# A change to a kernel

A Trainium2 kernel in raw Bass. Each change is traced through the code before it is run; then its result is given, and at the end why.

## The inputs

From the reference program:

~~~python
kernel_name = 'mk_gnn_preln_d2_gnn_r64_08cb88'
~~~

The reference program's inputs, by name, type and shape:

~~~text
x: float32 [10000, 512]
src: int32 [2500]
dst: int32 [2500]
edge_attr_20: float32 [2500, 20]
edge_attr_3: float32 [2500, 3]
edge_weight: float32 [2500]
L0_gnn_W_in2f_s: float32 [128, 128]
L0_gnn_W_in2f_v: float32 [128, 128]
L0_gnn_Wf1: float32 [20, 128]
L0_gnn_bf1: float32 [128]
L0_gnn_Wf2: float32 [128, 768]
L0_gnn_bf2: float32 [768]
L0_gnn_W1_s: float32 [256, 128]
L0_gnn_W1_v: float32 [256, 128]
L0_gnn_W2_s: float32 [128, 128]
L0_gnn_W2_v: float32 [128, 128]
L1_gnn_Wq: float32 [512, 512]
L1_gnn_bq: float32 [512]
L1_gnn_Wkv: float32 [1024, 512]
L1_gnn_bkv: float32 [1024]
L1_gnn_Wo: float32 [512, 512]
L1_gnn_bo: float32 [512]
~~~

## The kernel

This version passes the check below. Parts that the changes do not touch are left out, as marked.

~~~python
import math
import numpy as np
import concourse.bass as bass
from concourse import mybir
from contextlib import ExitStack
P = 128
N = 10000
E = 2500
D = 512
C = 128
H = 8
DH = D // H
NRBF = 20
NT = 20
EP = NT * P
G = P - 1
ROWS = EP + 1
KW = G * NT + 1
NHI = N // P + 1
Q = 4
NONE = N
NOROW = 30000
OFF = 20000
PEEL = 4
PEEL_A = 6
CH = 1024
FLAT = N * D // P
EPS = 1e-5
Y0 = 1.0 / math.sqrt(4.0 * math.pi)
Y1 = math.sqrt(3.0 / (4.0 * math.pi))
BIG = 3.0e38
H_SCALE = 2.0 ** 11
W_TOP = 2.0 ** 14
EXPONENT = 0x7F800000
ONE_OVER = 254 << 23
def wait(eng, sem, n):
    if isinstance(n, int) and n <= 0:
        return
    eng.wait_ge(sem, n)
def dma_count(t, b):
    return 8 * (t - b) + 16
def apart(eng, made, *values):
    for v in values:
        if not isinstance(v, int):
            eng.lower_val(v)
    eng.wait_ge(made, 8)
def real(t):
    return not isinstance(t, int) or 0 <= t < NT
def chunk_width(c):
    return FLAT - c * CH if isinstance(c, int) and c == 2 * NT - 1 else CH
def over_tiles(eng, lag, step, peel=PEEL):
    for tau in range(peel):
        step(tau, tau % 2)
    with eng.Fori(0, (NT - peel) // 2) as k:
        step(2 * k + peel, 0)
        step(2 * k + peel + 1, 1)
    for tau in range(NT, NT + lag):
        step(tau, tau % 2)
def gnn_kernel(nc, x, src_cols, edge_cols, f_t, rcut_cols, r_cols,
               w_s, w_v, wf1, bf1, wf2, bf2, w1s, w1v_t, w2s, w2v,
               wq, bq, wk, bk, wv, bv, wo, bo2, out,
               psort, skey, drec, table, x1c):
    f32 = mybir.dt.float32
    i32 = mybir.dt.int32
    bf16 = mybir.dt.bfloat16
    f16 = mybir.dt.float16
    MID = EP // 2
    ALU = mybir.AluOpType
    ACT = mybir.ActivationFunctionType
    AX = mybir.AxisListType
    RC, RF = 1.0 / math.sqrt(C), 1.0 / math.sqrt(2 * C)
    SC_A = Y0 * RC * RF
    SC_B = Y1 / math.sqrt(3.0) * RC * RF
    SC_C = Y1 * RC * RF * RC
    SC_D = Y0 * RC * RF * RC
    SC_S2 = RC
    SCALE = 1.0 / math.sqrt(DH)
    x_flat = x.rearrange("n d -> (n d)").rearrange("(p f) -> p f", p=P)
    out_flat = out.rearrange("n d -> (n d)").rearrange("(p f) -> p f", p=P)
    ctx = ExitStack()
    with ctx:
        def sb(name, shape, dt=f32):
            return ctx.enter_context(nc.sbuf_tensor(name, shape, dt))
        def pb(name, shape, dt=f32):
            return ctx.enter_context(nc.psum_tensor(name, shape, dt))
        def sem(name):
            return ctx.enter_context(nc.semaphore(name))
        def pair(name, shape, dt=f32):
            return [sb(f"{name}{b}", shape, dt) for b in range(2)]
        def sems(name):
            return [sem(f"{name}{b}") for b in range(2)]
        WT = sb("WT", [P, 4, EP])
        XO = sb("XO", [P, NT, D])
# ... lines 94 to 98 left out
        WA = sb("WA", [P, 4, 4, D])
        wq_sb, wk_sb, wv_sb, wo_sb = (WA[:, k] for k in range(4))
        early = WA[:, 3].rearrange("p k d -> p (k d)")
        w_s_sb, w_v_sb, w1v_t_sb, w1vt_b_sb, w2v_sb, wva, wvb = (early[:, k * C:(k + 1) * C] for k in range(7))
# ... lines 103 to 128 left out
        ident, upto, before = sb("ident", [P, P]), sb("upto", [P, P]), sb("before", [P, P])
# ... lines 130 to 143 left out
        M = pair("M", [P, 6, C])
        Pt = pair("Pt", [P, D])
        Dr = pair("Dr", [P, 3 * C])
        xg = pair("xg", [P, D])
        base = pair("base", [P, CH + 2 * H])
        qk, hs_o = sb("qk", [P, 2, D]), sb("hs_o", [P, 4, D])
        sz, se, sp = ([Dr[b][:, k * C:(k + 1) * C] for b in range(2)] for k in range(3))
# ... lines 151 to 199 left out
        spare = XO[:, 5:10, :].rearrange("p a d -> p (a d)")[:, 80:].bitcast(bf16)
        by_src = Sort("src", key_col_i[:, :], rank_s,
                      spare[:, EP:EP + NT * NHI].rearrange("p (t c) -> p t c", t=NT),
                      spare[:, 0:EP].rearrange("p (t c) -> p t c", t=NT),
                      free[0:NHI, 0:EP], key_row[0:NHI, :], M[0],
                      0, [hT[b][:, 0:Q * P // 2].bitcast(bf16) for b in range(2)], h)
        by_dst = Sort("dst", edge_i[:, :, 0], rank_d,
                      free[:, 2 * EP:2 * EP + NT * NHI // 2].bitcast(bf16).rearrange("p (t c) -> p t c", t=NT),
                      vw_f[:, :].bitcast(bf16).rearrange("p (t c) -> p t c", t=NT),
# ... lines 209 to 213 left out
        d_cols = sem("d_cols")
        d_wf, d_wl0, d_wl1 = sem("d_wf"), sem("d_wl0"), sem("d_wl1")
        d_init, d_bias = sem("d_init"), sem("d_bias")
        g_const = sem("g_const")
        v_const = sem("v_const")
        v_keys = sem("v_keys")
        v_unit, s_unit = sem("v_unit"), sem("s_unit")
        p_wv = sem("p_wv")
        p_pre, v_hid, s_soft, p_filt, s_filt, v_filt = (
            sem(n) for n in ("p_pre", "v_hid", "s_soft", "p_filt", "s_filt", "v_filt"))
        base_in, base_out, v_base, g_base = sems("base_in"), sems("base_out"), sem("v_base"), sem("g_base")
        a_x = sems("a_x")
        av_mom, as_std, av_nb, as_h, av_hd, ap_T, as_hT, ap_X, av_M, ap_O, as_D, as_S, av_P = (
# ... lines 227 to 232 left out
        b_x, b_P = sems("b_x"), sems("b_P")
        bv_mask, bv_carry, bp_cum, bp_st, bv_neg, bv_pos, bs_exp, bs_ln, bv_sp, bp_s2, bv_x1, bv_xo = (
            sem(n) for n in ("bv_mask", "bv_carry", "bp_cum", "bp_st", "bv_neg", "bv_pos", "bs_exp", "bs_ln",
                             "bv_sp", "bp_s2", "bv_x1", "bv_xo"))
        v_sorted = sem("v_sorted")
        b_x1c = sems("b_x1c")
# ... lines 239 to 243 left out
        (cv_stats, cv_mom, cs_std, cv_nb, cs_hd, cs_hs, cp_Td, cs_hTd, cv_hTd, cp_Ts, cs_hTs, cv_hTs,
         cp_q, cp_k, cp_v, cv_q, cv_k, cv_a, cp_aT, cs_aT, cv_fwd, cv_e, cp_E, cs_ex, cv_mask,
         cv_v, cv_carry, cv_vw, cp_cum, cv_den, cv_o, cp_oT, cs_oT, cp_y, cv_y, cg_y) = (
            sem("c_" + n) for n in (
                "stats mom std nb hd hs Td hTd_hi hTd_lo Ts hTs_hi hTs_lo q k v qs ks a aTp aTs fwd e E ex mask "
                "vs carry vw cum den o oTp oTs yp yv yg").split())
        def add_bias(eng, c, b, added):
            width = chunk_width(c)
            if not isinstance(c, int):
                apart(eng, g_const, dma_count(c, b))
            wait(eng, base_in[b], dma_count(c, b))
            k, w = max(width // D, 1), min(width, D)
            v = base[b][:, 0:width].rearrange("p (k d) -> p k d", k=k)
            eng.tensor_tensor(v, v, bo_rot[:, 0:w].unsqueeze(1).broadcast_to([P, k, w]), ALU.add)\
               .then_inc(added, 1)
        def high_rows(eng, s):
            for r in range(-(-NT // 8)):
                eng.wait_ge(s.p_turn, r + 1)
                w = min(8, NT - 8 * r) * P
                out, turned = s.hi_rows[:, 8 * P * r:8 * P * r + w], s.rows_bank[:, :].bitcast(bf16)[0:NHI, 0:w]
                if s is by_src:
                    eng.activation(out, turned, ACT.Copy).then_inc(s.s_turn, 1)
                else:
                    eng.tensor_copy(out, turned).then_inc(s.s_turn, 1)
        block = ctx.enter_context(nc.Block())
        @block.sync
        def _(sp_):
# ... lines 271 to 275 left out
            eng.dma_start(bf1_sb[:, :], bf1).then_inc(d_wf, 16)
            eng.dma_start(wf2_sb[:, :, :], wf2).then_inc(d_wf, 16)
            eng.dma_start(bf2_sb[:, :], bf2).then_inc(d_wf, 16)
            eng.dma_start(rcut[:, :], rcut_cols).then_inc(d_wl0, 16)
            eng.dma_start(r_sb[:, :, :], r_cols).then_inc(d_wl0, 16)
            for dst, src in ((w_s_sb, w_s), (w_v_sb, w_v), (w1v_t_sb, w1v_t[0]), (w1vt_b_sb, w1v_t[1]),
                             (w2s_sb, w2s), (w2v_sb, w2v)):
                eng.dma_start(dst[:, :], src).then_inc(d_wl0, 16)
            eng.dma_start(w1s_sb[:, :, :], w1s).then_inc(d_wl0, 16)
            eng.dma_start(bo_rot[:, :], bass.AP(bo2.tensor, 0, [[0, P // 8], [D // 8, 8], [1, D]]))\
               .then_inc(d_bias, 16)
            eng.wait_ge(g_const, 8)
            eng.dma_start(psort[0:1, :], zero_row[:, :]).then_inc(d_init, 16)
            eng.dma_start(skey[0:1, :], none_i[:, 0:1]).then_inc(d_init, 16)
            eng.dma_start(drec[0:1, :], none_i[:, :]).then_inc(d_init, 16)
            eng.dma_start(table.rearrange("(p f) one -> p (f one)", p=P), norow_i).then_inc(d_init, 16)
            for dst, src in ((bq_sb, bq), (bk_sb, bk), (bv_sb, bv), (bo_sb, bo2[:, 0:D])):
                eng.dma_start(dst[:, :], src.partition_broadcast(P)).then_inc(d_bias, 16)
            def sorted_columns(rows, w, s):
                with nc.allow_non_contiguous_dma(reason="columns of keys"):
                    for k, dst in enumerate((ko_i, kn_i)):
                        eng.dma_start(dst[:, :, 0:w], bass.AP(rows.tensor, w * k, [[w, P], [w * G, NT], [1, w]]))\
                           .then_inc(s, 16)
            def base_load(c, b):
                w = chunk_width(c)
                wait(eng, base_out[b], dma_count(c - 2, b))
                eng.dma_start(base[b][:, 0:w], x_flat[:, bass.ds(c * CH, w)]).then_inc(base_in[b], 16)
            def base_store(c, b, added, n):
                w = chunk_width(c)
                wait(eng, added, n)
                eng.dma_start(out_flat[:, bass.ds(c * CH, w)], base[b][:, 0:w]).then_inc(base_out[b], 16)
            def step_a(tau, b):
                if real(tau):
                    base_load(tau, b)
                if real(tau - 1):
                    base_store(tau - 1, 1 - b, v_base, tau)
                if isinstance(tau, int) and tau == 2:
                    eng.wait_ge(by_src.v_rank, NT // Q + 1)
                    eng.wait_ge(by_dst.v_rank, NT // Q + 1)
                    for dst, src in ((wq_sb, wq), (wk_sb, wk), (wv_sb, wv)):
                        eng.dma_start(dst, src).then_inc(d_wl1, 16)
                if isinstance(tau, int) and tau == PEEL_A + 5:
                    eng.wait_ge(g_skey, 16 * NT)
                    eng.wait_ge(v_hid, EP // D + 2)
                    eng.wait_ge(p_filt, 4 * EP // D)
                    sorted_columns(skey, 1, d_sk)
                    eng.dma_start(src_keys, bass.AP(skey.tensor, 0, [[0, P], [1, KW + 1]])).then_inc(d_sk, 16)
            over_tiles(eng, 2, step_a, PEEL_A + 6)
            for b in range(2):
                eng.wait_ge(a_scat[b], 8 * NT)
            def step_b(tau, b):
                if real(tau):
                    wait(eng, bp_st, tau - 1)
                    eng.dma_start(Pt[b][:, :], psort[bass.ds(G * tau, P), :]).then_inc(b_P[b], 16)
                if isinstance(tau, int) and tau == 1:
                    eng.wait_ge(v_sorted, 1)
                    for q in range(2):
                        eng.wait_ge(a_drec[q], 8 * NT)
                    sorted_columns(drec, 2, d_dk)
                    eng.dma_start(records,
                                  bass.AP(drec.tensor, 0, [[0, P], [1, 2 * (KW + 1)]])).then_inc(d_dk, 16)
                    eng.wait_ge(d_wl1, 48)
                    eng.dma_start(wo_sb, wo).then_inc(d_wl1, 16)
                if real(tau - 2):
                    base_load(tau - 2 + NT, b)
                    if not isinstance(tau, int) or tau > 2:
                        base_store(tau - 3 + NT, 1 - b, g_base, tau - 2)
                    wait(eng, bv_x1, tau - 1)
                    eng.dma_start(x1c[bass.ds(P * (tau - 2), P), :], XO[:, tau - 2, :]).then_inc(b_x1c[b], 16)
            over_tiles(eng, 2, step_b)
            base_store(2 * NT - 1, 1, g_base, NT)
            for b in range(2):
                eng.wait_ge(base_out[b], 16 * NT)
                eng.wait_ge(b_x1c[b], 8 * NT)
                eng.wait_ge(c_out[b], 8 * NT)
        @block.gpsimd
        def _(eng):
            eng.iota(dist[:, :], [[1, P]], base=0, channel_multiplier=-1,
                     allow_small_or_imprecise_dtypes=True).then_inc(g_const, 1)
            eng.memset(zero_row[:, :], 0.0).then_inc(g_const, 1)
            eng.memset(none_i[:, :], NONE).then_inc(g_const, 1)
            eng.memset(eps[:, :], EPS).then_inc(g_const, 1)
            eng.memset(half[:, :], 0.5).then_inc(g_const, 1)
            eng.memset(norow_i, NOROW).then_inc(g_const, 1)
            eng.iota(slot_i[:, :], [[P, NT]], base=0, channel_multiplier=1).then_inc(g_const, 1)
            eng.iota(lane[:, :], [[1, P]], base=0, channel_multiplier=0,
                     allow_small_or_imprecise_dtypes=True).then_inc(g_const, 1)
            def wait_apart(eng, s, n):
                if not isinstance(n, int):
                    apart(eng, g_const, n)
                wait(eng, s, n)
            def gather(dst, src, idx, rows, s):
                eng.indirect_dma_start(out=dst, out_offset=None, in_=src,
                                       in_offset=bass.IndirectOffsetOnAxis(ap=idx, axis=0),
                                       bounds_check=rows - 1, oob_is_err=False).then_inc(s, 16)
            def scatter(dst, idx, src, rows, s):
                eng.indirect_dma_start(out=dst, out_offset=bass.IndirectOffsetOnAxis(ap=idx, axis=0),
                                       in_=src, in_offset=None,
                                       bounds_check=rows - 1, oob_is_err=False).then_inc(s, 16)
            def pick(name, t, b, column, users):
                s = g_idx[name]
                for u_ in users:
                    wait_apart(eng, u_[b], dma_count(t - 2, b))
                eng.tensor_copy(idx[name][b][:, :], column[:, t] if len(column.shape) == 3
                                else column[:, bass.ds(t, 1)]).then_inc(s, 1)
                wait_apart(eng, s, t + 1)
                return idx[name][b][:, :]
            eng.wait_ge(v_keys, 1)
            for tau in range(2):
                gather(xg[tau][:, :], x, pick("xa", tau, tau, xidx, []), N, a_x[tau])
            eng.wait_ge(d_init, 64)
            for s in sorts:
                eng.wait_ge(s.v_rank, NT // Q + 1)
            def spread(tau, steps):
                if not isinstance(tau, int) or not 0 <= tau < steps:
                    return ()
                return range(NT * tau // steps, NT * (tau + 1) // steps)
            def step_a(tau, b):
                if real(tau) and not (isinstance(tau, int) and tau < 2):
                    wait_apart(eng, as_h, tau - 1)
                    gather(xg[b][:, :], x, pick("xa", tau, b, xidx, [a_x]), N, a_x[b])
                if real(tau - 5):
                    t = tau - 5
                    wait_apart(eng, av_P, t + 1)
                    wait_apart(eng, as_S, t + 1)
                    scatter(psort, pick("pa", t, 1 - b, rank_s, [a_scat]), Pt[1 - b][:, :], ROWS, a_scat[1 - b])
                if real(tau - 2):
                    scatter(drec, pick("ra", tau - 2, b, rank_d, [a_drec]),
                            pick("ea", tau - 2, b, edge_i, [a_drec]), ROWS, a_drec[b])
                for t in spread(tau - 2, PEEL_A + 2):
                    scatter(skey, rank_s[:, t:t + 1], key_col_i[:, t:t + 1], ROWS, g_skey)
            over_tiles(eng, 5, step_a, PEEL_A + 4)
            eng.wait_ge(d_bias, 80)
            eng.wait_ge(v_sorted, 1)
            def step_b(tau, b):
                if real(tau):
                    wait_apart(eng, bv_x1, tau - 1)
                    gather(xg[b][:, :], x, pick("xb", tau, b, sx_i, [b_x]), N, b_x[b])
                if real(tau - 2):
                    add_bias(eng, tau - 2 + NT, b, g_base)
                for t in spread(tau, PEEL_A + 2):
                    scatter(table, srow_i[:, t:t + 1], slot_i[:, t:t + 1], N, g_table)
            over_tiles(eng, 2, step_b, PEEL_A + 2)
            eng.wait_ge(v_sorted, 2)
            eng.wait_ge(g_table, 16 * NT)
            td, ts = (td0, td1), (ts0, ts1)
            def lookups(t, b):
                dst_rows = pick("xc", t, b, dx_i, [c_x, c_td])
                gather(xd[b][:, :], x, dst_rows, N, c_x[b])
                gather(td[b][:, :], table, dst_rows, N, c_td[b])
                gather(ts[b][:, :], table, pick("sc", t, b, ds_i, [c_ts]), N, c_ts[b])
            def updated(t, b):
                wait_apart(eng, c_x[b], dma_count(t, b))
                wait_apart(eng, c_td[b], dma_count(t, b))
                gather(xd[b][:, :], x1c, td[b][:, :], EP, c_xd[b])
                wait_apart(eng, c_ts[b], dma_count(t, b))
                gather(xg[b][:, :], x1c, ts[b][:, :], EP, c_xs[b])
            def step_c(tau, b):
                if real(tau - 1):
                    if isinstance(tau, int) and tau == 1:
                        for q in range(2):
                            eng.wait_ge(b_x1c[q], 8 * NT)
                    updated(tau - 1, 1 - b)
                if real(tau - 2):
                    t = tau - 2
                    wait_apart(eng, cv_y, t - 1)
                    wait_apart(eng, c_xd[b], dma_count(t, b))
                    eng.tensor_tensor(xb[b][:, :], xd[b][:, :], bo_sb[:, :], ALU.add).then_inc(cg_y, 1)
                if real(tau):
                    wait_apart(eng, cs_hs, tau - 1)
                    wait_apart(eng, cg_y, tau - 1)
                    lookups(tau, b)
                if isinstance(tau, int) and tau == 0:
                    for q in range(2):
                        eng.wait_ge(base_out[q], 16 * NT)
                        eng.memset(va[q][:, D:D + H], 1.0).then_inc(g_ones, 1)
                if real(tau - 4):
                    t = tau - 4
                    wait_apart(eng, cv_y, t + 1)
                    scatter(out, pick("oc", t, b, drow_i, [c_out]), y[b][:, :], N, c_out[b])
                if isinstance(tau, int) and 1 <= tau < PEEL:
                    if tau == 1:
                        eng.wait_ge(bv_xo, NT)
                    for t in range(NT):
                        if t % (PEEL - 1) == tau - 1:
                            scatter(out, srow_i[:, t:t + 1], XO[:, t, :], N, cg_src)
                    if tau == PEEL - 1:
                        eng.wait_ge(cg_src, 16 * NT)
            over_tiles(eng, 4, step_c)
            for b in range(2):
                eng.wait_ge(c_out[b], 8 * NT)
        @block.scalar
        def _(eng):
            eng.wait_ge(g_const, 8)
            def earlier(s, g):
                eng.wait_ge(s.p_hist, g + 1)
                w = Q if g < NT // Q - 1 else Q - 1
                last = eng.activation(s.earlier[:, (Q * g + 1) * P:(Q * g + 1 + w) * P],
                                      s.sums_bank[0:NHI, 0:w * P], ACT.Copy)
                if w < Q:
                    last = eng.activation(s.total, s.sums_bank[0:NHI, w * P:Q * P], ACT.Copy)
                last.then_inc(s.s_hist, 1)
            high_rows(eng, by_src)
            for g in range(NT // Q):
                for s in sorts:
                    earlier(s, g)
                if g == 0:
                    eng.wait_ge(v_hid, EP // D + 1)
                    eng.activation(fe[:, :], fe[:, :], ACT.Exp).then_inc(s_soft, 1)
                    eng.wait_ge(s_soft, 1)
                    eng.activation(fe[:, :], fe[:, :], ACT.Ln, bias=half[:, :], scale=0.5).then_inc(s_soft, 1)
            for c in range(EP // D):
                for k in (0, 2):
                    eng.wait_ge(p_filt, 4 * c + k + 1)
                    eng.activation(WT[:, k, c * D:(c + 1) * D], banks[4 + k][:, :], ACT.Identity,
                                   bias=bf2_sb[:, k:k + 1]).then_inc(s_filt, 1)
            eng.wait_ge(v_unit, 1)
            eng.activation(rn[:, :], rn2[:, :], ACT.Sqrt).then_inc(s_unit, 1)
            def step_a(tau, b):
                if isinstance(tau, int) and 3 <= tau < 6:
                    i, w = tau - 3, (wq_sb, wk_sb, wv_sb)[tau - 3]
                    eng.wait_ge(d_wl1, 48)
                    wait(eng, s_norm, i)
                    eng.activation(squares, w.rearrange("p k d -> p (k d)"), ACT.Square,
                                   accum_out=norm2[:, i:i + 1]).then_inc(s_norm, 1)
                if real(tau):
                    wait(eng, av_mom, 2 * (tau + 1))
                    eng.activation(std[b][:, 0:1], mv[b][:, 1:2], ACT.Sqrt, bias=eps[:, :]).then_inc(as_std, 1)
                    wait(eng, av_nb, 2 * (tau + 1))
                    wait(eng, ap_T, tau - 1)
                    eng.activation(h[b][:, :], xg[b][:, :], ACT.Relu, bias=nb[b][:, 0:1],
                                   scale=rstd[b][:, 0:1]).then_inc(as_h, 1)
                if real(tau - 1):
                    t, q = tau - 1, 1 - b
                    wait(eng, ap_T, t + 1)
                    wait(eng, ap_X, t - 1)
                    eng.activation(hT[q][:, 0:C], banks[1][:, 0:C], ACT.Copy)
                    eng.activation(hT[q][:, C:5 * C], banks[0][:, :], ACT.Copy).then_inc(as_hT, 1)
                if real(tau - 3):
                    t, q = tau - 3, 1 - b
                    apart(eng, g_const, t + 1, t - 1)
                    wait(eng, ap_O, t + 1)
                    wait(eng, av_P, t - 1)
                    eng.activation(Dr[q][:, :], banks[4][:, 0:3 * C], ACT.Copy,
                                   scale=rcut[:, bass.ds(t, 1)]).then_inc(as_D, 1)
                    apart(eng, g_const, dma_count(t - 2, q))
                    wait(eng, a_scat[q], dma_count(t - 2, q))
                    eng.activation(Pt[q][:, 0:C], banks[4][:, 3 * C:4 * C], ACT.Copy,
                                   scale=rcut[:, bass.ds(t, 1)]).then_inc(as_S, 1)
            over_tiles(eng, 3, step_a, PEEL_A)
            eng.wait_ge(p_norm, 1)
            eng.activation(norm[:, :], banks[7][:, 0:3], ACT.Sqrt).then_inc(s_norm, 1)
            eng.wait_ge(av_M, NT)
            eng.wait_ge(v_scale, 5)
            for i, w in enumerate((wq_sb, wk_sb, wv_sb)):
                eng.activation(w_parts[:, i, 0], w, ACT.Copy, scale=w_scale[:, i:i + 1]).then_inc(s_w, 1)
            def step_b(tau, b):
                if real(tau - 1):
                    t, q = tau - 1, 1 - b
                    wait(eng, bv_neg, t + 1)
                    eng.activation(se[q][:, :], se[q][:, :], ACT.Exp).then_inc(bs_exp, 1)
                    wait(eng, bs_exp, t + 1)
                    eng.activation(se[q][:, :], se[q][:, :], ACT.Ln, bias=half[:, :], scale=0.5)\
                       .then_inc(bs_ln, 1)
            over_tiles(eng, 2, step_b)
            def step_c(tau, b):
                if real(tau - 2):
# ... lines 543 to 566 left out
                if real(tau - 1):
                    t, q = tau - 1, 1 - b
                    wait(eng, cp_aT, t + 1)
                    wait(eng, cv_e, t - 1)
                    first = 0 if isinstance(t, int) and t == 0 else 1
                    eng.activation(aT[q][:, first:P], banks[5][0:H, first:P], ACT.Copy, scale=SCALE)\
                       .then_inc(cs_aT, 1)
            over_tiles(eng, 2, step_c)
        @block.tensor
        def _(eng):
# ... lines 577 to 582 left out
            def turn(s):
                eng.wait_ge(s.v_hot, 2)
                for r in range(-(-NT // 8)):
                    wait(eng, s.s_turn, r)
                    for t in range(8 * r, min(8 * r + 8, NT)):
                        last = eng.transpose(s.rows_bank[:, :].bitcast(bf16)[0:NHI, (t % 8) * P:(t % 8 + 1) * P],
                                             s.hi_hot[:, t, :], ident_b[:, :])
                    last.then_inc(s.p_turn, 1)
            def histogram(s, g):
                eng.wait_ge(s.v_hot, 3)
                wait(eng, s.s_hist, g)
                for j in range(Q):
                    o = s.sums_bank[0:NHI, j * P:(j + 1) * P]
                    for t in range(Q * g, Q * g + j + 1):
                        last = eng.matmul(o, s.hi_hot[:, t, :], s.lo_hot[:, t, :],
                                          start=(t == Q * g), stop=False)
                    last = eng.matmul(o, ident_h, s.earlier[:, Q * g * P:(Q * g + 1) * P], start=False, stop=True)
                last.then_inc(s.p_hist, 1)
            def starts(s):
                eng.wait_ge(s.v_first, 2)
                eng.wait_ge(v_const, 7)
                eng.matmul(s.sums_bank[0:NHI, P:P + 1], upto[0:NHI, 0:NHI], s.sum[:, :], start=True, stop=True)\
                   .then_inc(s.p_hist, 1)
            def same_high(s, r):
                wait(eng, s.v_same, r)
                eng.wait_ge(s.s_turn, -(-NT // 8))
                for t in range(Q * r, Q * r + Q):
                    rows = s.hi_rows[:, t * P:(t + 1) * P]
                    last = eng.matmul(s.rows_bank[:, (t % Q) * P:(t % Q + 1) * P], rows, rows, start=True, stop=True)
                last.then_inc(s.p_same, 1)
# ... lines 613 to 634 left out
            for c in range(EP // D):
                eng.wait_ge(v_hid, EP // D + 2)
                for k in range(4):
                    if c > 0:
                        eng.wait_ge(v_filt if k % 2 else s_filt, 2 * (c - 1) + k // 2 + 1)
                    eng.matmul(banks[4 + k][:, :], wf2_sb[:, k, :], fz[:, c * D:(c + 1) * D],
                               start=True, stop=True).then_inc(p_filt, 1)
# ... lines 642 to 653 left out
            def step_a(tau, b):
                if real(tau - 2):
                    t = tau - 2
                    wait(eng, as_hT, t + 1)
                    wait(eng, av_M, t)
                    eng.matmul(banks[3][:, 0:C], w_s_sb[:, :], hT[b][:, 0:C], start=True, stop=True)
                    eng.matmul(banks[2][:, :], w_v_sb[:, :], hT[b][:, C:5 * C], start=True, stop=True)\
                       .then_inc(ap_X, 1)
                if real(tau - 1):
                    t, q = tau - 1, 1 - b
                    wait(eng, as_h, t + 1)
                    wait(eng, as_hT, t)
                    eng.transpose(banks[1][:, 0:C], h[q][:, 0:C], ident[:, :])
                    hv = h[q][:, C:4 * C].rearrange("p (c i) -> p i c", i=3)
                    for i in range(3):
                        eng.transpose(banks[0][:, i * C:(i + 1) * C], hv[:, i, :], ident[:, :])
                    wait(eng, av_hd, t + 1)
                    eng.transpose(banks[0][:, 3 * C:4 * C], hd[q][:, :], ident[:, :]).then_inc(ap_T, 1)
                if real(tau - 3):
                    t, q = tau - 3, 1 - b
                    wait(eng, av_M, t + 1)
                    wait(eng, as_S, t)
                    wait(eng, av_P, t)
                    for i in range(3):
                        eng.matmul(banks[4][:, i * C:(i + 1) * C], M[q][:, 3 + i, :], wvb[:, :],
                                   start=True, stop=True)
                    eng.matmul(banks[4][:, 3 * C:4 * C], M[q][:, 0, :], w1s_sb[:, 0, :], start=True, stop=False)
                    eng.matmul(banks[4][:, 3 * C:4 * C], M[q][:, 1, :], w1s_sb[:, 1, :], start=False, stop=True)
                    eng.matmul(banks[5][:, 0:C], M[q][:, 2, :], wva[:, :], start=True, stop=True)\
                       .then_inc(ap_O, 1)
            over_tiles(eng, 3, step_a, PEEL_A)
            eng.wait_ge(s_norm, 3)
            eng.wait_ge(v_scale, 1)
            eng.matmul(banks[7][:, 0:3], ones, norm2[:, :], start=True, stop=True).then_inc(p_norm, 1)
            def step_b(tau, b):
                if real(tau - 1):
                    t, q = tau - 1, 1 - b
# ... lines 691 to 698 left out
                if real(tau - 2):
# ... lines 700 to 702 left out
                    eng.matmul(banks[3][:, 0:C], sp[b][:, :], w2s_sb[:, :], start=True, stop=True).then_inc(bp_s2, 1)
            over_tiles(eng, 2, step_b)
            eng.wait_ge(d_wl1, 64)
            eng.wait_ge(s_w, 3)
            eng.wait_ge(v_scale, 8)
            def project(bank, h_parts, w, s):
                parts = ((0, 0), (0, 1), (1, 0))
                for k in range(4):
                    for i, (a, c) in enumerate(parts):
                        last = eng.matmul(bank[:, :], h_parts[:, a, k * C:(k + 1) * C], w_parts[:, w, c, k, :],
                                          start=(k == 0 and i == 0), stop=(k == 3 and i == 2))
                last.then_inc(s, 1)
            def step_c(tau, b):
# ... lines 716 to 721 left out
                if real(tau - 2):
                    apart(eng, g_const, tau - 1)
                    wait(eng, cv_e, tau - 1)
                    wait(eng, cs_aT, tau - 1)
# ... lines 726 to 764 left out
                if real(tau - 2):
                    wait(eng, cs_oT, t2 + 1)
                    if not isinstance(t2, int) or t2 < NT - 1:
                        wait(eng, cv_carry, t2 + 2)
                    for k in range(4):
                        last = eng.matmul(banks[7][:, :], oT[b][:, k * C:(k + 1) * C], wo_sb[:, k, :],
                                          start=(k == 0), stop=(k == 3))
                    last.then_inc(cp_y, 1)
            over_tiles(eng, 2, step_c)
        @block.vector
        def _(eng):
            def by_tile(row):
                return row[:, :].rearrange("p (t e) -> p t e", t=NT)
            def link(ins, s, n):
                ins.then_inc(s, 1)
                wait(eng, s, n)
            eng.wait_ge(g_const, 8)
            eng.tensor_scalar(ident_b[:, :], dist[:, :], 0.0, None, ALU.is_equal).then_inc(v_const, 1)
            eng.tensor_scalar(ident[:, :], dist[:, :], 0.0, None, ALU.is_equal).then_inc(v_const, 1)
# ... lines 784 to 809 left out
            def same_before(s, r):
                eng.wait_ge(s.p_same, r + 1)
                wait(eng, s.p_rank, r - 1)
                eng.tensor_tensor(s.same_keys[r % 2].rearrange("p (t e) -> p t e", t=Q),
                                  s.rows_bank[:, :].rearrange("p (t e) -> p t e", t=Q),
                                  before[:, :].unsqueeze(1).broadcast_to([P, Q, P]), ALU.mult).then_inc(s.v_same, 1)
            def take_ranks(s, r):
                eng.wait_ge(s.p_rank, r + 1)
                p = s.looked_up[r % 2][:, :].rearrange("p (t e) -> p t e", t=Q)
                wait(eng, s.v_rank, r - 1)
                eng.tensor_tensor(p, s.sums_bank[:, :].rearrange("p (t e) -> p t e", t=Q),
                                  s.lo_hot[:, Q * r:Q * r + Q, :], ALU.mult).then_inc(s.v_prod, 1)
                eng.wait_ge(s.v_prod, r + 1)
                eng.tensor_reduce(s.count[:, Q * r:Q * r + Q], p, AX.X, ALU.add).then_inc(s.v_rank, 1)
# ... lines 824 to 866 left out
            eng.wait_ge(v_unit, 5)
            eng.wait_ge(d_bias, 80)
            def step_a(tau, b):
                if real(tau):
                    wait(eng, a_x[b], dma_count(tau, b))
                    eng.bn_stats(st[b][:, 0:6], xg[b][:, :]).then_inc(av_mom, 1)
                    apart(eng, g_const, 2 * tau + 1)
                    wait(eng, av_mom, 2 * tau + 1)
                    eng.bn_aggr(mv[b][:, 0:2], st[b][:, 0:6]).then_inc(av_mom, 1)
                if real(tau - 1):
                    t, q = tau - 1, 1 - b
                    wait(eng, as_h, t + 1)
                    wait(eng, ap_T, t - 1)
                    hv = h[q][:, C:4 * C].rearrange("p (c i) -> p i c", i=3)
                    eng.tensor_scalar(hd[q][:, :], hv[:, 0, :], u[:, t, 0:1], None, ALU.mult).then_inc(av_hdp, 1)
                    wait(eng, av_hdp, 2 * t + 1)
                    eng.scalar_tensor_tensor(hd[q][:, :], hv[:, 1, :], u[:, t, 1:2], hd[q][:, :],
                                             ALU.mult, ALU.add).then_inc(av_hdp, 1)
                    wait(eng, av_hdp, 2 * t + 2)
                    eng.scalar_tensor_tensor(hd[q][:, :], hv[:, 2, :], u[:, t, 2:3], hd[q][:, :],
                                             ALU.mult, ALU.add).then_inc(av_hd, 1)
                if real(tau - 4):
                    t = tau - 4
                    wait(eng, as_D, t + 1)
                    wait(eng, a_scat[b], dma_count(t - 2, b))
                    pv = Pt[b][:, C:4 * C].rearrange("p (c i) -> p i c", i=3)
                    for i in range(3):
                        last = eng.scalar_tensor_tensor(pv[:, i, :], banks[5][:, 0:C], ur[:, t, i:i + 1],
                                                        Dr[b][:, i * C:(i + 1) * C], ALU.mult, ALU.add)
                    last.then_inc(av_P, 1)
                if real(tau):
                    wait(eng, as_std, tau + 1)
                    eng.reciprocal(rstd[b][:, 0:1], std[b][:, 0:1]).then_inc(av_nb, 1)
                    wait(eng, av_nb, 2 * tau + 1)
                    eng.scalar_tensor_tensor(nb[b][:, 0:1], mv[b][:, 0:1], -1.0, rstd[b][:, 0:1],
                                             ALU.mult, ALU.mult).then_inc(av_nb, 1)
                if real(tau - 2):
                    t = tau - 2
                    wait(eng, ap_X, t + 1)
                    wait(eng, ap_O, t - 1)
                    w = [WT[:, k, bass.ds(P * t, P)] for k in range(4)]
                    stt = eng.scalar_tensor_tensor
                    stt(M[b][:, 0, :], banks[3][:, 0:C], SC_A, w[0], ALU.mult, ALU.mult)
                    stt(M[b][:, 2, :], banks[3][:, 0:C], SC_C, w[2], ALU.mult, ALU.mult)
                    stt(M[b][:, 1, :], banks[2][:, 3 * C:4 * C], SC_B, w[1], ALU.mult, ALU.mult)
                    stt(M[b][:, 3:6, :], banks[2][:, 0:3 * C].rearrange("p (i c) -> p i c", i=3), SC_D,
                        w[3].unsqueeze(1).broadcast_to([P, 3, C]), ALU.mult, ALU.mult).then_inc(av_M, 1)
                if real(tau):
                    add_bias(eng, tau, b, v_base)
            over_tiles(eng, 4, step_a, PEEL_A)
            eng.wait_ge(d_sk, 48)
            eng.tensor_copy(sk_f[:, :], src_keys)
            eng.tensor_copy(kn_f[:, :], kn_i[:, :, 0])
            eng.tensor_scalar(sx_i[:, :], ko_i[:, :, 0], float(N - 1), None, ALU.min)
            eng.tensor_copy(sk_c[:, :], ko_i[:, :, 0]).then_inc(bv_sk, 1)
            eng.wait_ge(bv_sk, 1)
            def last_rows(key_c, rows_i, s, n):
                eng.tensor_tensor(cont[:, :], key_c[:, :], kn_f[:, :], ALU.is_equal).then_inc(s, 1)
                eng.wait_ge(s, n)
                eng.scalar_tensor_tensor(cont[:, :], cont[:, :], float(OFF), key_c[:, :], ALU.mult, ALU.add)\
                   .then_inc(s, 1)
                eng.wait_ge(s, n + 1)
                eng.memset(cont[0:1, :], float(OFF)).then_inc(s, 1)
                eng.wait_ge(s, n + 2)
                eng.tensor_copy(rows_i[:, :], cont[:, :]).then_inc(s, 1)
                eng.wait_ge(s, n + 3)
            last_rows(sk_c, srow_i, bv_sk, 2)
            eng.nop().then_inc(v_sorted, 1)
            eng.wait_ge(s_norm, 3)
            eng.memset(ones, 1.0).then_inc(v_scale, 1)
            eng.wait_ge(s_norm, 4)
            eng.tensor_scalar(norm[:, :], norm[:, :], 1e-18, 1e18, ALU.max, ALU.min).then_inc(v_scale, 1)
            eng.wait_ge(v_scale, 2)
            eng.tensor_scalar(pow2[:, :], norm[:, :].bitcast(i32), EXPONENT, None, ALU.bitwise_and).then_inc(v_scale, 1)
            eng.wait_ge(v_scale, 3)
            eng.tensor_scalar(inv2[:, :], pow2[:, :], -1.0, float(ONE_OVER), ALU.mult, ALU.add).then_inc(v_scale, 1)
            eng.wait_ge(v_scale, 4)
            eng.tensor_scalar(descale[:, :], pow2[:, :].bitcast(f32), 1.0 / (W_TOP * H_SCALE), None, ALU.mult)
            eng.tensor_scalar(w_scale[:, :], inv2[:, :].bitcast(f32), W_TOP, None, ALU.mult).then_inc(v_scale, 1)
            eng.wait_ge(v_scale, 5)
            for i, w in enumerate((wq_sb, wk_sb, wv_sb)):
                eng.wait_ge(s_w, i + 1)
                eng.scalar_tensor_tensor(w_parts[:, i, 1], w, w_scale[:, i:i + 1], w_parts[:, i, 0],
                                         ALU.mult, ALU.subtract).then_inc(v_scale, 1)
            def masks(t, b, keys, col, s):
                eng.scalar_tensor_tensor(mask[b][:, 1:P], keys[:, bass.ds(G * t + 1, G)], col[:, bass.ds(t, 1)],
                                         upto[:, 1:P], ALU.is_equal, ALU.mult)
                eng.tensor_scalar(mask[b][:, 0:1], keys[:, bass.ds(G * t + G, 1)], col[:, bass.ds(t, 1)], None,
                                  ALU.is_equal).then_inc(s, 1)
            def dst_records():
                eng.wait_ge(d_dk, 48)
                rec = records.rearrange("p (e two) -> p e two", two=2)
                eng.tensor_copy(dk_f[:, :], rec[:, :, 0])
                eng.tensor_copy(kn_f[:, :], kn_i[:, :, 0])
                eng.tensor_scalar(dx_i[:, :], ko_i[:, :, 0], float(N - 1), None, ALU.min)
                eng.tensor_scalar(ds_i[:, :], ko_i[:, :, 1], float(N - 1), None, ALU.min)
                eng.tensor_copy(dk_c[:, :], ko_i[:, :, 0]).then_inc(bv_sk, 1)
                eng.wait_ge(bv_sk, 6)
                last_rows(dk_c, drow_i, bv_sk, 7)
                eng.nop().then_inc(v_sorted, 1)
            def step_b(tau, b):
                if isinstance(tau, int) and tau == PEEL - 1:
                    dst_records()
                if real(tau - 1) and (not isinstance(tau, int) or tau - 1 > 0):
                    t, q = tau - 1, 1 - b
                    wait(eng, b_P[q], dma_count(t, q))
# ... lines 973 to 999 left out
                if real(tau - 4):
                    t = tau - 4
                    wait(eng, b_x1c[b], dma_count(t, b))
                    eng.tensor_tensor(XO[:, t, :], XO[:, t, :], bo_sb[:, :], ALU.add).then_inc(bv_xo, 1)
            over_tiles(eng, 4, step_b)
            def step_c(tau, b):
                if real(tau - 2):
                    t = tau - 2
                    wait(eng, cs_aT, t + 1)
                    if not isinstance(t, int) or t > 0:
                        eng.tensor_copy(aT[b][:, 0:1], mT[1 - b][:, P - 1:P]).then_inc(cv_fwd, 1)
                    else:
                        eng.nop().then_inc(cv_fwd, 1)
                    wait(eng, cv_fwd, 4 * t + 1)
# ... lines 1014 to 1031 left out
                if real(tau):
# ... lines 1033 to 1035 left out
                    eng.bn_stats(st[b][:, 6:12], xg[b][:, :]).then_inc(cv_stats, 2)
                    apart(eng, g_const, 2 * (tau + 1))
                    wait(eng, cv_stats, 2 * (tau + 1))
                    eng.bn_aggr(mv[b][:, 0:2], st[b][:, 0:6])
# ... lines 1040 to 1050 left out
                if real(tau):
# ... lines 1052 to 1054 left out
                    eng.scalar_tensor_tensor(nb[b][:, :], mv[b][:, 0:4:2], -1.0, rstd[b][:, :],
                                             ALU.mult, ALU.mult).then_inc(cv_nb, 1)
                if isinstance(tau, int) and tau == 0:
                    eng.tensor_tensor(same[:, 1:KW + 1], dk_f[0:H, 1:KW + 1], dk_f[0:H, 0:KW], ALU.is_equal)
                    eng.memset(same[:, 0:1], 0.0).then_inc(bv_sk, 1)
# ... lines 1060 to 1094 left out
                if real(tau - 1):
                    wait(eng, cp_v, t + 1)
                    eng.scalar_tensor_tensor(va[q][:, 0:D], banks[3][:, :], descale[:, 2:3], bv_sb[:, :],
                                             ALU.mult, ALU.add).then_inc(cv_v, 1)
                    if not isinstance(t, int) or t > 0:
                        wait(eng, cv_v, t + 1)
                        eng.tensor_copy(va[q][0:1, 0:D], banks[4][0:1, :])
                        eng.tensor_copy(va[q][0:1, D:D + H], banks[7][0:1, 0:H]).then_inc(cv_carry, 1)
                    else:
                        eng.nop().then_inc(cv_carry, 1)
                if real(tau):
                    wait(eng, cs_hTs, tau + 1)
                    eng.scalar_tensor_tensor(hTs[b][:, 1], banks[0][:, :], H_SCALE, hTs[b][:, 0],
                                             ALU.mult, ALU.subtract).then_inc(cv_hTs, 1)
            over_tiles(eng, 3, step_c, PEEL_A)
def _tiles(a, fill):
    rest = np.full((EP - E,) + a.shape[1:], fill, a.dtype)
    a = np.concatenate([a, rest]).reshape((NT, P) + a.shape[1:])
    return np.ascontiguousarray(np.swapaxes(a, 0, 1))
def _blocks(w):
    return np.ascontiguousarray(w.T.reshape(4, C, D).transpose(1, 0, 2))
def kernel(**inputs):
    import concourse.bacc as _bacc
    from concourse.bass_utils import run_bass_kernel_spmd as _run
    a = {k: np.asarray(v) for k, v in inputs.items()}
    src, dst = a["src"], a["dst"]
    l0 = {k[len("L0_gnn_"):]: v for k, v in a.items() if k.startswith("L0_gnn_")}
    l1 = {k[len("L1_gnn_"):]: v for k, v in a.items() if k.startswith("L1_gnn_")}
    w_kv = l1["Wkv"].reshape(H, 2, DH, D)
    b_kv = l1["bkv"].reshape(H, 2, DH)
    order = [
        ("x", a["x"]),
        ("src_cols", _tiles(src, NONE)), ("edge_cols", _tiles(np.stack([dst, src], 1), NONE)),
        ("f_t", np.ascontiguousarray(np.concatenate(
            [a["edge_attr_20"], np.zeros((EP - E, NRBF), a["edge_attr_20"].dtype)]).T)),
# ... lines 1130 to 1136 left out
        ("w2s", l0["W2_s"]), ("w2v", l0["W2_v"]),
        ("wq", _blocks(l1["Wq"])), ("bq", l1["bq"].reshape(1, D)),
        ("wk", _blocks(w_kv[:, 0].reshape(D, D))), ("bk", b_kv[:, 0].reshape(1, D)),
        ("wv", _blocks(w_kv[:, 1].reshape(D, D))), ("bv", b_kv[:, 1].reshape(1, D)),
        ("wo", _blocks(l1["Wo"])), ("bo2", np.concatenate([l1["bo"], l1["bo"]]).reshape(1, 2 * D)),
    ]
    nc = _bacc.Bacc("TRN2", target_bir_lowering=False, num_devices=1)
    arrays, args = {}, {}
    for name, v in order:
        v = np.ascontiguousarray(v)
        arrays[name + "_dram"] = v
        args[name] = nc.dram_tensor(name + "_dram", v.shape, mybir.dt.from_np(v.dtype), kind="ExternalInput").ap()
    f32, i32 = mybir.dt.float32, mybir.dt.int32
    args["out"] = nc.dram_tensor("out_dram", (N, D), f32, kind="ExternalOutput").ap()
    for name, shape, dt in (("psort", (ROWS, D), f32), ("skey", (ROWS, 1), i32), ("drec", (ROWS, 2), i32),
                            ("table", (P * 80, 1), i32), ("x1c", (EP, D), f32)):
        args[name] = nc.dram_tensor(name + "_scratch", shape, dt).ap()
    gnn_kernel(nc, **args)
    r = _run(nc, [arrays], core_ids=[0])
    return r.results[0]["out_dram"]
~~~

## The check

Each version is built for the chip and then run in the instruction-level simulator with its race detector on. The run must end, and the outputs must be finite and agree with the reference within bounds. A version can fail by a data race, a semaphore race, a deadlock, NaN or inf, wrong values, a read of memory that it has not written, or a refusal by the build. The simulator fills memory that was never written with NaN and refuses most reads of bytes that still belong to an earlier tile.

## Change 1, to the kernel above

~~~diff
--- before.py
+++ after.py
@@ -25,6 +25,9 @@
 PEEL_A = 6
 CH = 1024
 FLAT = N * D // P
+NCH = -(-FLAT // CH)
+FIRST = 14
+REST = NCH - FIRST - NT
 EPS = 1e-5
 Y0 = 1.0 / math.sqrt(4.0 * math.pi)
 Y1 = math.sqrt(3.0 / (4.0 * math.pi))
@@ -47,7 +50,7 @@
 def real(t):
     return not isinstance(t, int) or 0 <= t < NT
 def chunk_width(c):
-    return FLAT - c * CH if isinstance(c, int) and c == 2 * NT - 1 else CH
+    return FLAT - c * CH if isinstance(c, int) and c == NCH - 1 else CH
 def over_tiles(eng, lag, step, peel=PEEL):
     for tau in range(peel):
         step(tau, tau % 2)
@@ -304,16 +307,25 @@
                 w = chunk_width(c)
                 wait(eng, added, n)
                 eng.dma_start(out_flat[:, bass.ds(c * CH, w)], base[b][:, 0:w]).then_inc(base_out[b], 16)
+            base_load(0, 0)
+            base_load(1, 1)
+            base_store(0, 0, g_base, 1)
+            with eng.Fori(0, (FIRST - 2) // 2) as k:
+                for b in range(2):
+                    base_load(2 * k + 2 + b, b)
+                    base_store(2 * k + 1 + b, 1 - b, g_base, 2 * k + 2 + b)
             def step_a(tau, b):
                 if real(tau):
-                    base_load(tau, b)
-                if real(tau - 1):
-                    base_store(tau - 1, 1 - b, v_base, tau)
-                if isinstance(tau, int) and tau == 2:
+                    base_load(FIRST + tau, b)
+                if isinstance(tau, int) and tau == 0:
+                    base_store(FIRST - 1, 1, g_base, FIRST)
+                elif real(tau - 1):
+                    base_store(FIRST + tau - 1, 1 - b, v_base, tau)
+                if isinstance(tau, int) and tau in (2, 4, 6):
                     eng.wait_ge(by_src.v_rank, NT // Q + 1)
                     eng.wait_ge(by_dst.v_rank, NT // Q + 1)
-                    for dst, src in ((wq_sb, wq), (wk_sb, wk), (wv_sb, wv)):
-                        eng.dma_start(dst, src).then_inc(d_wl1, 16)
+                    dst, src = ((wq_sb, wq), (wk_sb, wk), (wv_sb, wv))[tau // 2 - 1]
+                    eng.dma_start(dst, src).then_inc(d_wl1, 16)
                 if isinstance(tau, int) and tau == PEEL_A + 5:
                     eng.wait_ge(g_skey, 16 * NT)
                     eng.wait_ge(v_hid, EP // D + 2)
@@ -336,16 +348,16 @@
                                   bass.AP(drec.tensor, 0, [[0, P], [1, 2 * (KW + 1)]])).then_inc(d_dk, 16)
                     eng.wait_ge(d_wl1, 48)
                     eng.dma_start(wo_sb, wo).then_inc(d_wl1, 16)
-                if real(tau - 2):
-                    base_load(tau - 2 + NT, b)
-                    if not isinstance(tau, int) or tau > 2:
-                        base_store(tau - 3 + NT, 1 - b, g_base, tau - 2)
+                if isinstance(tau, int) and 0 <= tau - 2 < REST:
+                    base_load(FIRST + NT + tau - 2, b)
+                if isinstance(tau, int) and 0 <= tau - 3 < REST:
+                    base_store(FIRST + NT + tau - 3, 1 - b, g_base, FIRST + tau - 2)
+                if real(tau - 2):
                     wait(eng, bv_x1, tau - 1)
                     eng.dma_start(x1c[bass.ds(P * (tau - 2), P), :], XO[:, tau - 2, :]).then_inc(b_x1c[b], 16)
-            over_tiles(eng, 2, step_b)
-            base_store(2 * NT - 1, 1, g_base, NT)
+            over_tiles(eng, 2, step_b, REST + 4)
             for b in range(2):
-                eng.wait_ge(base_out[b], 16 * NT)
+                eng.wait_ge(base_out[b], 8 * NCH)
                 eng.wait_ge(b_x1c[b], 8 * NT)
                 eng.wait_ge(c_out[b], 8 * NT)
         @block.gpsimd
@@ -384,6 +396,10 @@
             for tau in range(2):
                 gather(xg[tau][:, :], x, pick("xa", tau, tau, xidx, []), N, a_x[tau])
             eng.wait_ge(d_init, 64)
+            eng.wait_ge(d_bias, 80)
+            with eng.Fori(0, FIRST // 2) as k:
+                for b in range(2):
+                    add_bias(eng, 2 * k + b, b, g_base)
             for s in sorts:
                 eng.wait_ge(s.v_rank, NT // Q + 1)
             def spread(tau, steps):
@@ -411,8 +427,8 @@
                 if real(tau):
                     wait_apart(eng, bv_x1, tau - 1)
                     gather(xg[b][:, :], x, pick("xb", tau, b, sx_i, [b_x]), N, b_x[b])
-                if real(tau - 2):
-                    add_bias(eng, tau - 2 + NT, b, g_base)
+                if isinstance(tau, int) and 0 <= tau - 2 < REST:
+                    add_bias(eng, FIRST + NT + tau - 2, b, g_base)
                 for t in spread(tau, PEEL_A + 2):
                     scatter(table, srow_i[:, t:t + 1], slot_i[:, t:t + 1], N, g_table)
             over_tiles(eng, 2, step_b, PEEL_A + 2)
@@ -447,7 +463,7 @@
                     lookups(tau, b)
                 if isinstance(tau, int) and tau == 0:
                     for q in range(2):
-                        eng.wait_ge(base_out[q], 16 * NT)
+                        eng.wait_ge(base_out[q], 8 * NCH)
                         eng.memset(va[q][:, D:D + H], 1.0).then_inc(g_ones, 1)
                 if real(tau - 4):
                     t = tau - 4
@@ -492,8 +508,8 @@
             eng.wait_ge(v_unit, 1)
             eng.activation(rn[:, :], rn2[:, :], ACT.Sqrt).then_inc(s_unit, 1)
             def step_a(tau, b):
-                if isinstance(tau, int) and 3 <= tau < 6:
-                    i, w = tau - 3, (wq_sb, wk_sb, wv_sb)[tau - 3]
+                if isinstance(tau, int) and 0 <= tau - NT < 3:
+                    i, w = tau - NT, (wq_sb, wk_sb, wv_sb)[tau - NT]
                     eng.wait_ge(d_wl1, 48)
                     wait(eng, s_norm, i)
                     eng.activation(squares, w.rearrange("p k d -> p (k d)"), ACT.Square,
@@ -912,7 +928,7 @@
                     stt(M[b][:, 3:6, :], banks[2][:, 0:3 * C].rearrange("p (i c) -> p i c", i=3), SC_D,
                         w[3].unsqueeze(1).broadcast_to([P, 3, C]), ALU.mult, ALU.mult).then_inc(av_M, 1)
                 if real(tau):
-                    add_bias(eng, tau, b, v_base)
+                    add_bias(eng, FIRST + tau, b, v_base)
             over_tiles(eng, 4, step_a, PEEL_A)
             eng.wait_ge(d_sk, 48)
             eng.tensor_copy(sk_f[:, :], src_keys)
~~~

### Trace

1. The hunks in order.
 - Constants `NCH`, `FIRST`, `REST` are added. `chunk_width` tests `NCH - 1` instead of `2 * NT - 1`.
 - Sync gains a prologue and a `Fori` that load and store early chunks (`base`, `base_in`, `base_out`, `g_base`). Its `step_a` shifts chunks by `FIRST`, and wq, wk, wv load at tau 2, 4, 6 (`WA`, `d_wl1`).
 - Sync `step_b` handles `REST` chunks, its peel becomes `REST + 4`, the trailing `base_store` goes, and the final wait reads `8 * NCH`.
 - Gpsimd gains a `d_bias` wait and a `Fori` of `add_bias`. Its `step_b` adds `REST` chunks, and `step_c` waits `8 * NCH`.
 - Scalar's `squares` activations move from tau 3..5 to tau 20..22.
 - Vector's `add_bias` takes chunk `FIRST + tau`.

2. Constants. FLAT = 10000*512/128 = 40000, and 40000/1024 = 39.06, so NCH = 40 and REST = 40-14-20 = 6. Chunk 39 has width 40000-39936 = 64, as before. `8 * NCH` = 320 = `16 * NT`, so the final counts are unchanged.

3. Sync prologue. `base_load(0, 0)` needs dma_count(-2,0) = 0 and `base_load(1, 1)` needs dma_count(-1,1) = 0; `wait` skips both. `base_store(0, 0, g_base, 1)` follows. The loop runs 6 trips.
 - k=0: load 2 waits `base_out[0]` >= 16 (chunk 0 stored), store 1 waits `g_base` 2, load 3 waits `base_out[1]` >= 16, store 2 waits `g_base` 3.
 - k=3: load 8 waits 64 (chunks 0, 2, 4, 6), store 7 waits 8, load 9 waits 64, store 8 waits 9.
 - k=5: load 12 waits 96, store 11 waits 12, load 13 waits 96, store 12 waits 13.
 Every store names the buffer of its chunk's parity, and each load follows the full store of the chunk two before it.

4. Handover into `step_a`. Tau 0: load 14 waits `base_out[0]` >= dma_count(12,0) = 112, the seven even chunks 0..12. Then `base_store(FIRST - 1, 1, g_base, FIRST)` stores 13 after `g_base` 14. Tau 1: load 15 waits 112 on the odd side, and store 14 waits `v_base` 1. Middle, tau = 2k+12 at k=0: load 26, store 25 waiting `v_base` 12. Tau 20: only store 33 from `base[1]`, waiting `v_base` 20. The `elif` is not lost for symbolic tau, since `real` returns True there. The first suspicion, a skipped or doubled chunk at the seam, is closed by these counts.

5. Sync `step_b`. Tau 2 loads 34, waiting `base_out[0]` >= 272; seventeen even chunks 0..32 give exactly 272. Tau 3 loads 35, waiting 272 on the odd side, and stores 34 from `base[0]` with `g_base` 15. Tau 7 loads 39 and stores 38 with 19. Tau 8 stores 39 from `base[1]` with 20. The peel is 10, so taus 2..8 are ints and the `isinstance` guards do not drop a chunk; (20-10)/2 = 5 trips remain. The removed trailing store is replaced by tau 8.

6. Gpsimd. The early loop's 7 trips cover chunks 0..13. In `add_bias` a symbolic c takes `apart` and then waits `base_in[b]` >= dma_count: 16 for chunks 0 and 1, 112 for 12 and 13. `step_b` peels 8, so taus 2..7 are ints and cover 34..39, waiting `base_in[0]` >= 288 for 34, the eighteenth even load. `g_base` ends at 20 with this engine its only incrementer. Each operand is f32 in SBUF, legal for GpSimd.

7. Does the bias exist before the first early add? `bo_rot` is one of five DMAs on `d_bias`; `eng.wait_ge(d_bias, 80)` precedes the loop and 5*16 = 80. Because all five are counted, the total 80 needs each one complete, as the Trainium skill's DMA page requires of completion counts. The rotation pattern depends on p only and every chunk start is a multiple of 512, so chunk numbering does not alter values. Chunk 39 uses k=1, w=64.

8. Vector. `add_bias(eng, FIRST + tau, b, v_base)` covers 14..33; FIRST is even, so parity holds. Tau 0 waits `base_in[0]` >= dma_count(14,0) = 128, the eighth even load. That load follows the store of chunk 12, which follows gpsimd's add. So the change of adding engine is ordered both ways through DMA completions.

9. Can the early work deadlock? Sync waits `g_base` before tau 0. Gpsimd reaches its adds after `v_keys`, `d_init` 64 and `d_bias` 80; all the DMAs printed for these two counts are issued on sync before `base_load(0, 0)`, needing only `g_const` 8 from gpsimd's first instructions. The printed `d_wf` and `d_wl0` loads also precede it. The gpsimd loop precedes its sort waits, and its trips need only sync. Later, sync tau 8 needs `g_base` 20, which needs gpsimd tau 7 and `bv_x1` 6; sync has issued Pt loads through 8 by then. No cycle appears.

10. Could `base` overlay sort scratch? Some `Sort` arguments are left out. The first two loads were already issued without a sort wait, over the same columns 0..1023, so the early bytes written are the same; later early chunks reuse just those columns. Writes to `out` before the sort meet no other early writer in the printed lines, and the later scatters follow gpsimd's `base_out` waits at 320.

11. Weights. Each of taus 2, 4, 6 waits both `v_rank` counts, then loads index 0, 1, 2. `d_wl1` reaches 48 only when all three land. Sync then waits 48 before `wo` takes it to 64. Scalar's `eng.wait_ge(d_wl1, 48)` now sits in the tail; sync tau 6 needs only `v_base` 6, so it is reachable.

12. Scalar tail. `over_tiles(eng, 3, ...)` runs taus 20, 21, 22, so i = 0, 1, 2 and `s_norm` reaches 3. Tensor and vector wait `s_norm` 3 after their own `step_a`; neither is needed for scalar's tail to proceed. Vector at tau 23 waits `as_D` 20, issued by scalar at tau 22 after the third square.

13. What might `squares` overlap now that it is written late? Its definition is left out. Vector's `sk_f` write, gpsimd's phase b, and sync's `records` (after `v_sorted`) all follow `as_D` 20, and ScalarE's queue is strict FIFO by the Trainium skill's PSUM page, so they follow the squares. The access that no longer follows them is sync's tau 11 DMA into `src_keys`, `ko_i`, `kn_i`: formerly behind `v_base` 11 and hence behind scalar taus 3..5, now possibly concurrent with taus 20..22. Whether the bytes overlap cannot be told; the printed lines show no overlap.

14. Weighing. Chunk counts, parities, semaphore totals and peel lengths all agree, and no printed access is left unordered. The riskiest new access is gpsimd's early in-place add on `base`, closed by `wait(eng, base_in[b], dma_count(c, b))` with the `d_bias` wait. The residual doubt is the unseen placement of `squares`. The forecast is that the version passes.

Verdict before the run: it passes the check (chance of passing: 77 in 100).

### Result

The version failed with a semaphore race.

~~~text
SemaphoreRace: SP (I-363) increments semaphore 193:b_x1c1 from 144 to 160 and is not ordered after DVE (I-3882)'s wait for it >= 144, which can be met by SP (I-357) (incremented it to 144) and also by this update: on hardware the wait may pass after either.
~~~

## Trying a fix

SP's 144-to-160 update of `b_x1c1` is the `x1c` store of tile 19, at sync tau 21. DVE's wait for 144 is tile 17's, since `dma_count(17, 1)` = 144. Before the change, tau 21 ran `base_load(39, 1)`, which waited for chunk 37's store, queued behind tile 17's `x1c` store. Guarding `base_load` with `tau - 2 < REST` removed that wait. The remaining `bv_x1` 20 likely comes before DVE's tile 17 wait, and no Pt load remains at tau 20 whose completion could stand in. A repair must order each tail store after the previous store on its semaphore. Waiting on sync for that store's count does so directly; tau 20 lost the same wait, so both tail steps get it.

~~~diff
--- before.py
+++ after.py
@@ -355,4 +355,6 @@
                 if real(tau - 2):
                     wait(eng, bv_x1, tau - 1)
+                    if isinstance(tau, int) and tau >= NT:
+                        eng.wait_ge(b_x1c[b], dma_count(tau - 4, b))
                     eng.dma_start(x1c[bass.ds(P * (tau - 2), P), :], XO[:, tau - 2, :]).then_inc(b_x1c[b], 16)
             over_tiles(eng, 2, step_b, REST + 4)
~~~

At tau 20 sync waits `b_x1c[0]` >= 144 and at tau 21 `b_x1c[1]` >= 144, each the ninth store of its parity, already issued. The last increments therefore follow the increments that DVE's waits count. No deadlock arises, because those stores need nothing issued later, and the final totals stay 160. The remaining risk is a fault in phase c that this one hid, or an earlier step whose ordering rests on left-out lines. Chance of passing: 86 in 100.

The patched version passed the check.

The run confirms that the two tail waits close the race; the patched version was not run on a chip. This cures the fault and keeps the whole change. It gives up having stores 17 and 19 in flight together. The "must" of the try is too strict: ordering store 19 after vector's tile 17 wait, for example by a sync wait for `bv_xo` 18, would also satisfy the rule. The place of the `bv_x1` update was a guess at left-out lines. No run tested the tau 20 wait alone; it is likely spare, as tile 19's `Pt` load still follows store 16.

## Why change 1 failed

For a wait for at least a count, an uncounted increment by which it can also be met is safe only when ordered after that wait or after the increments counted. In the earlier trips, vector's wait for a later `Pt` load likely supplied the second order.

A chip could be harmed (not run): by the Trainium skill's DMA page, two DMAs in flight on one semaphore can fill a count with mixed engine increments, and vector would then add `bo_sb` into `XO` while store 17 still reads it.

The trace in hindsight. Step 5 missed the fault. It followed `base` through sync's `step_b` and stopped at the chunk counts, without visiting the `x1c` store that stayed in the same block. It treated the deleted `base_load(tau - 2 + NT, b)` as bias traffic only, though that call carried `wait(eng, base_out[b], dma_count(c - 2, b))` on each trip from tau 2 through tau 21.

Listing what sync still waits for at tau 21 shows one item, `bv_x1` 20. Vector's reader sits at `real(tau - 4)`, so its tile 17 wait falls in trip 21, the trip in which tile 19 is stored. No printed wait puts store 19 after either that wait or store 17's completion; the patched version adds the latter.

Step 14's "no printed access is left unordered" was therefore false. The chunk, parity and count arithmetic of steps 2 to 8 holds on recount.

To carry over. When a change drops a per-trip load or store from a DMA queue, list the waits that went with it, and for each wait on a remaining semaphore check, in the last trips too, that every increment it does not count is ordered after that wait or after the increments it counts.
